# Two-layer Perceiver with cross-attention, self-attention and expert feed-forward layers

A Trainium2 kernel in raw Bass, and a series of changes to it. Each change is traced through the code, then its result is given.

The kernel runs a two-layer Perceiver on 64 query rows of width 128 against 6272 context positions, taken in `NB` = 13 chunks of up to 512 columns and `NG` = 4 groups of four heads. Each engine has its own hand-ordered program: the sync queue loads data and stacks keys, the tensor engine multiplies into the eight banks of `ps`, the scalar engine takes exponentials, the vector engine reduces maxima and normalises, and GPSIMD sets constants and scales keys. Counting semaphores order the programs against each other. Layer 1's keys begin while layer 0's cross-attention ends: chunk 0 goes through bank 7 (`k1_first`) and is squared by the vector engine, while chunks 1 to 12 go through banks 0 and 1, are counted by `k_proj`, and are squared by the scalar engine, which counts them in `k_sq`. The tensor, scalar and vector engines each walk these key steps with their own `keys_until`, up to limits held mostly in `PE_KEYS`, `ACT_KEYS`, `DVE_KEYS`, `PE_KEYS_IN_MAXIMA` and `DVE_KEYS_IN_MAXIMA`.

## The inputs

The reference program's inputs, by name, type and shape:

~~~text
x: float32 [1, 64, 128]
ctx_1024: float32 [1, 6272, 128]
L0_xattn_Wq: float32 [128, 128]
L0_xattn_bq: float32 [128]
L0_xattn_Wk: float32 [128, 128]
L0_xattn_bk: float32 [128]
L0_xattn_Wv: float32 [128, 128]
L0_xattn_bv: float32 [128]
L0_xattn_Wo: float32 [128, 128]
L0_xattn_bo: float32 [128]
L0_attn_Wq: float32 [16, 64, 128]
L0_attn_bq: float32 [16, 64]
L0_attn_Wk: float32 [16, 64, 128]
L0_attn_bk: float32 [16, 64]
L0_attn_Wv: float32 [16, 64, 128]
L0_attn_bv: float32 [16, 64]
L0_attn_proj: float32 [1024, 128]
L0_ffn_router_w: float32 [128, 8]
L0_ffn_w1: float32 [8, 128, 128]
L0_ffn_w2: float32 [8, 128, 128]
L0_ffn_shared_gate_up: float32 [128, 256]
L0_ffn_shared_down: float32 [128, 128]
L0_ffn_shared_gate_w: float32 [128, 1]
L1_xattn_Wq: float32 [128, 128]
L1_xattn_bq: float32 [128]
L1_xattn_Wk: float32 [128, 128]
L1_xattn_bk: float32 [128]
L1_xattn_Wv: float32 [128, 128]
L1_xattn_bv: float32 [128]
L1_xattn_Wp: float32 [128, 128]
L1_xattn_bp: float32 [128]
L1_xattn_q_gamma: float32 [8]
L1_xattn_q_beta: float32 [8]
L1_xattn_k_gamma: float32 [8]
L1_xattn_k_beta: float32 [8]
L1_attn_qkv_w: float32 [384, 128]
L1_attn_qkv_b: float32 [384]
L1_attn_proj_w: float32 [128, 128]
L1_attn_proj_b: float32 [128]
L1_ffn_gate_w: float32 [128, 32]
L1_ffn_shared_gate_w: float32 [128, 256]
L1_ffn_shared_up_w: float32 [128, 256]
L1_ffn_shared_down_w: float32 [256, 128]
L1_ffn_routed_gate_w: float32 [32, 128, 256]
L1_ffn_routed_up_w: float32 [32, 128, 256]
L1_ffn_routed_down_w: float32 [32, 256, 128]
~~~

## The kernel

This version passes the check below. Parts that the changes do not touch are left out, as marked.

~~~python
from contextlib import ExitStack
import numpy as np
import concourse.bass as bass
from concourse import mybir
F32 = mybir.dt.float32
F32R = mybir.dt.float32r
U32 = mybir.dt.uint32
ALU = mybir.AluOpType
ACT = mybir.ActivationFunctionType
AX = mybir.AxisListType.X
P = 128
T = 64
D = 128
S = 6272
H = 16
DH = D // H
NG = 4
HG = H // NG
GC = HG * DH
GQ = HG * T
NT = S // P
BT = 4
NB = -(-NT // BT)
CW = BT * P
AUG = DH + 1
SH = 16
SD = 64
NP_ = SH // 2
E0, E1 = 8, 32
F0, F1 = 128, 256
EW = 3 * F1
EPS = 1e-5
XSCALE = DH ** -0.5
QROWS = 3 * GC
COPIES = P // GC
KC = [(0, 2), (2, 4), (4, 7), (7, 10), (10, NB)]
CTX_PIECES = [0, 512, 1536, 3072, 4608, S]
KEYS_AHEAD = 6
WARM = 4
KEY_COPIES = (0, 1, 0)
SHIFT_ROWS = (3, 7)
HALF = P // 2
STEPS_OF_GROUP = [[0]] + [[b, b + 1] for b in range(1, NB, 2)]
PROBS = 3
MAX_BANKS = (4, 5, 7)
ACC = 6
def pair_bank(k):
    return 4 + 2 * (k % 2)
def slot_list():
    out = [("shift", 0, 0)]
    for g in range(1, NG):
        out.append(("max", g, 0))
        if g > 1:
            out.append(("shift", g - 1, 0))
        out += [("max", g, k) for k in range(1, NB)]
    return out + [("shift", NG - 1, 0)]
SLOTS = slot_list()
EARLY_SLOTS = 2
def slots_of_steps():
    out, at = [], EARLY_SLOTS
    for n in range(NG * len(STEPS_OF_GROUP)):
        front, back = (0, 2) if n == 0 else (1, 1)
        out.append(([s for s in range(at, at + front) if s < len(SLOTS)],
                    [s for s in range(at + front, at + front + back) if s < len(SLOTS)]))
        at += front + back
    return out
STEP_SLOTS = slots_of_steps()
def uses(slots):
    return sum(2 if slot[0] == "max" else 1 for slot in slots)
MADE_OF_LAYER = NB + len(SLOTS)
READS_OF_LAYER = NB + uses(SLOTS)
def bank(s, p=0):
    return MAX_BANKS[(uses(SLOTS[:s]) + p) % 3]
def made(l, s):
    return l * MADE_OF_LAYER + NB + s
def reads_before(l, s):
    return l * READS_OF_LAYER + NB + uses(SLOTS[:s])
def score_bank(B):
    g, i = B // NB % NG, B % NB
    first = B - i
    return (2 * (first % 2), 2 - 2 * (first % 2), 4)[i % 3] if g + 1 == NG else 2 * (B % 2)
def score_user(B):
    return max((b for b in range(B - B % (NG * NB), B) if score_bank(b) == score_bank(B)), default=None)
STEPS = 2 * (NB + 1)
PE_KEYS = {"drain": 3, "o": 4, "x1": 6, "yT1": 7, "scores": 10, "probs": 11, "z": 12, "proj": 15, "ln2": 17, "y": 19,
           "yT3": 20, "q1": 21, "n1": 23}
PE_KEYS_IN_MAXIMA = {1: 24, 2: 25, 3: 26, 5: STEPS}
ACT_KEYS = {"drain": 4, "scores": 7, "vs": 12, "tab": 13, "sig": 17, "ln3": 19, "var": 20}
DVE_KEYS = {"ln1": 1, "qk": 2, "turned": 3, "z": 4, "h": 5, "hT": 6, "q1": 7, "n1": 8}
DVE_KEYS_IN_MAXIMA = {0: 9, 2: 10, 4: 11, 5: 12, 6: NB}
VALUE_BANKS = (5, 6, 3, 3, 1, 0, 1, 0, 1, 0, 1, 3, 2)
VALUES_IN_MAXIMA = {1: (2,), 3: (3,), 5: (4, 5), 6: (6,), 7: (7,), 8: (8,), 9: (9,), 12: (10,)}
ONE_VAR_BANK = 10
def var_bank(c):
    return 2 if c >= ONE_VAR_BANK else 2 + c % 2
def var_user(c):
    return max((b for b in range(c) if var_bank(b) == var_bank(c)), default=None)
def v_schedule(c):
    done = [0, 0, 1, 1, 2, 2] + [2 + min(6, -(-2 * n // 3)) + max(0, 3 * (n - 8) // 4) for n in range(NB)] + [NB - LAST_V]
    at = c + KEYS_AHEAD
    return range(done[at - 1] if at else 0, done[at] if c + 1 < NB else NB - LAST_V)
LAST_V = 2
def v_bank(l, c):
    return VALUE_BANKS[c] if l else 2 + c % 2
def v_user(l, c):
    return max((b for b in range(c) if v_bank(l, b) == v_bank(l, c)), default=None)
def width(c):
    return min(CW, S - c * CW)
def tiles(i):
    return min(BT, NT - i * BT)
HE_CHUNKS = [(0, 2), (2, 8), (8, 16), (16, 24), (24, E1)]
FIRST = [("wk0", P, D), ("bk0", P, 1)]
EARLY = [("wv0", P, D), ("wq0x3", P, NG * QROWS), ("bq0x3", QROWS, NG), ("wo0", P, D)]
LATE = [("wqa", P, SH * SD), ("wka", P, SH * SD), ("wva", P, SH * SD), ("proja", P, NP_ * D),
        ("bqa", P, NP_), ("bka", P, NP_), ("bva", P, SH),
        ("w1", P, (E0 + 2) * F0), ("w2", P, E0 * D), ("sdown0", P, D), ("router0", P, E0 + 1)]
CONST = [("ident", P, P), ("avg", P, P), ("sel", P, 2 * AUG), ("headmask", P, H), ("causal", P, T), ("iota", P, E1), ("cos", T, DH), ("sin", T, DH),
         ("qgb", QROWS, 2), ("kgb", P, 2), ("x", T, D)]
ROWS = [("bv0", T, D), ("bo0", T, D), ("bv1", T, D), ("bp1", T, D), ("bproj1", T, D), ("bqkv1", T, 3 * D)]
SMALL1 = [("wv1", P, D), ("wp1", P, D), ("wproj1", P, D), ("gate1", P, E1)]
RAW1 = [("wk1", P, D), ("wq1", P, D), ("cen", P, P), ("cen3", P, NG * QROWS), ("bk1", P, 1), ("bq1x3", QROWS, NG)]
TAIL1 = [("wqkv1", P, 3 * D), ("sgu1", P, 2 * F1), ("sdown1", P, 2 * D)]
PACKS = {"first": FIRST, "early": EARLY, "late": LATE, "const": CONST, "rows": ROWS, "small1": SMALL1, "raw1": RAW1, "tail1": TAIL1}
def words(pack):
    return sum(w for _, _, w in PACKS[pack])
NEAR = (3 * S - words("tail1")) // EW
assert (E1 - NEAR) * EW <= words("first") + words("early") + words("late")
def perceiver(nc, ctxT, packs, experts, out):
    with ExitStack() as ctx:
        def sb(name, shape, dt=F32):
            return ctx.enter_context(nc.sbuf_tensor(name, shape, dt))
        def sem(name):
            return ctx.enter_context(nc.semaphore(name))
        ps = ctx.enter_context(nc.psum_tensor("ps", [P, 8, 512], F32))
        arena = sb("arena", [P, 3 * S])
        ctx_sb, khi, klo = arena[:, 0:S], arena[:, S:2 * S], arena[:, 2 * S:3 * S]
        kst = sb("kst", [P, 2, S], F32R)
        qst = sb("qst", [P, NG, GQ], F32R)
        vaug = sb("vaug", [P, NT, H, AUG])
        prob = sb("prob", [P, PROBS, BT * GQ])
        w0 = sb("w0", [P, words("first") + words("early") + words("late")])
        consts = sb("consts", [P, words("const")])
        rows = sb("rows", [T, words("rows")])
        small1 = sb("small1", [P, words("small1")])
        wk1c = sb("wk1c", [P, D])
        wq1c = sb("wq1c", [P, D])
        qgb1 = sb("qgb1", [P, 2])
        spread = sb("spread", [P, P + COPIES - 1], F32R)
        qhl = sb("qhl", [P, 2 * T], F32R)
        bk1c = sb("bk1c", [P, 1])
        bk1g = sb("bk1g", [P, 1])
        bq1c = sb("bq1c", [P, 1])
        y = sb("y", [T, D])
        yT2 = sb("yT2", [P, 2 * T])
        attT = sb("attT", [P, T])
        avsb = sb("avsb", [P, GQ])
        eps_col = sb("eps_col", [P, 1])
        mx = sb("mx", [P, 2, NB])
        mtop = sb("mtop", [P, 2])
        mhl = sb("mhl", [P, 2, GC])
        mv = sb("mv", [T, 2])
        lnv = sb("lnv", [T, 1])
        rstd = sb("rstd", [T, 1])
        stat = sb("stat", [P, 4 * 16])
        st6, idx8 = stat[0:T, 34:40], stat[:, 48:56].bitcast(U32)
        mask4 = sb("mask4", [P, HG])
        view = {}
        late_at = words("first") + words("early")
        base = {"first": (w0, 0), "early": (w0, words("first")), "late": (w0, late_at), "const": (consts, 0), "rows": (rows, 0),
                "small1": (small1, 0), "raw1": (w0, late_at),
                "tail1": (arena, NEAR * EW)}
        for pack, items in PACKS.items():
            t, at = base[pack]
            for name, r, w in items:
# ... lines 175 to 186 left out
        s1_v = sa_k[0:T, 0:H * AUG].rearrange("p (h a) -> p h a", a=AUG)
        SL = (E0 + 2) // 2
        QROW = GQ + 2 * T
        f0_sig, f0_h, f0_hT = (flat[:, k * SL * F0:(k + 1) * SL * F0] for k in range(3))
        vflat = vaug.rearrange("p t h a -> p (t h a)")
        f1_mask, f1_x, f1_h1 = (vflat[:, k * E1 * T:(k + 1) * E1 * T].rearrange("p (e q) -> p e q", e=E1) for k in range(3))
        f1_he = (f1_x, f1_h1)
        f1_u, f1_sig, f1_h = (flat[0:T, k * 2 * F1:(k + 1) * 2 * F1].rearrange("p (w f) -> p w f", w=2) for k in range(3))
        f1_hT, y2, f1_row = flat[:, 1536:1792], flat[:, 1792:1920], flat[:, 1920:1984]
        q_h, q_l = qhl[:, 0:T], qhl[:, T:2 * T]
        def query_block(h):
            r = slice(h * GC, (h + 1) * GC)
            return qst[r, :, h * T:(h + 1) * T], ps[r, 4:8, QROW:QROW + T]
        def expert(e):
            return arena[:, e * EW:(e + 1) * EW] if e < NEAR else w0[:, (e - NEAR) * EW:(e - NEAR + 1) * EW]
        in_pack = {n: sem("in_" + n) for n in PACKS}
        in_ctx = [sem(f"in_ctx{i}") for i in range(len(CTX_PIECES) - 1)]
        in_stack = [[sem(f"in_stack{s}{k}") for k in range(len(KC))] for s in range(2)]
        in_exp = [sem(f"in_exp{i}") for i in range(3)]
# ... lines 206 to 209 left out
        k_split = sem("k_split")
        k_sq = sem("k_sq")
        k_var = sem("k_var")
        k_rstd = sem("k_rstd")
        k_scaled = sem("k_scaled")
        v_proj = sem("v_proj")
# ... lines 216 to 235 left out
        def nth(tag):
            return int(tag[2:]) + 1
        def ev(name):
            if name not in once:
                once[name] = sem(name)
            return once[name]
        block = ctx.enter_context(nc.Block())
        @block.sync
        def _(sp):
            def load(pack):
                t, at = base[pack]
                rmax = max(r for _, r, _ in PACKS[pack])
                sp.dma_start(t[0:rmax, at:at + words(pack)], packs[pack][0:rmax, :]).then_inc(in_pack[pack], 16)
            def stack(l, g, k):
                G = NG * l + g
                b0, b1 = KC[k]
                a, b = b0 * CW, min(b1 * CW, S)
                sp.wait_ge(k_split, l * NB + min(b1, NB))
                if G >= 2:
                    sp.wait_ge(scores_done, NB * (G - 2) + b1)
                else:
                    sp.wait_ge(ones_set, G + 1)
                for c, low in enumerate(KEY_COPIES):
                    sp.dma_start(kst[c:P:COPIES, G % 2, a:b].bitcast(F32),
                                 (klo if low else khi)[g * GC:(g + 1) * GC, a:b]).then_inc(in_stack[G % 2][k], 16)
            def load_experts(i, e0, e1):
                t, at = (arena, e0 * EW) if e0 < NEAR else (w0, (e0 - NEAR) * EW)
                sp.dma_start(t[:, at:at + (e1 - e0) * EW], experts[:, e0 * EW:e1 * EW]).then_inc(in_exp[i], 16)
            def ctx_piece(i):
                a, b = CTX_PIECES[i], CTX_PIECES[i + 1]
                sp.dma_start(ctx_sb[:, a:b], ctxT[:, a:b]).then_inc(in_ctx[i], 16)
# ... lines 267 to 302 left out
            load_experts(2, first, NEAR)
            sp.wait_ge(ev("out_ready"), 1)
            sp.dma_start(out, x).then_inc(out_stored, 16)
            sp.wait_ge(out_stored, 16)
        @block.gpsimd
        def _(pool):
            cols = kst[:, 0, :].bitcast(F32)
            nc.gpsimd.memset(cols[:, 0:2 * S // 3], 1.0)
            pool.wait_ge(ln_y, 1)
            nc.gpsimd.memset(cols[:, 2 * S // 3:S], 1.0).then_inc(ones_set, 1)
            pool.wait_ge(ones_set, 1)
            nc.gpsimd.memset(vaug[:, :, :, DH], 1.0).then_inc(v_ones, 1)
            pool.wait_ge(v_ones, 1)
            pool.wait_ge(q_ready, 2)
            nc.gpsimd.memset(kst[:, 1, :].bitcast(F32), 1.0).then_inc(ones_set, 1)
            pool.wait_ge(ones_set, 2)
            pool.wait_ge(av_done, NG * NB)
            for p in range(2):
                nc.gpsimd.memset(qst[p * HALF:p * HALF + GC, :, p * P + T:(p + 1) * P].bitcast(F32),
                                 0.0).then_inc(ev("shift_zero"), 1)
                pool.wait_ge(ev("shift_zero"), p + 1)
            for c in range(NB):
                a, b = c * CW, c * CW + width(c)
                pool.wait_ge(k_rstd, c + 1)
                nc.gpsimd.tensor_tensor(klo[:, a:b], klo[:, a:b], khi[:, a:b], ALU.mult).then_inc(k_scaled, 1)
        @block.scalar
        def _(act):
            n = [0]
            def link(ins):
                n[0] += 1
                ins.then_inc(act_step, 1)
                act.wait_ge(act_step, n[0])
            act.dma_start(consts[:, :], packs["const"]).then_inc(in_pack["const"], 16)
            nc.scalar.preload_act_table_set("natural_log_exp_and_others")
            def v_out(l, c):
                k = tiles(c)
                act.wait_ge(v_proj, l * NB + c + 1)
                nc.scalar.activation(vaug[:, BT * c:BT * c + k, :, 0:DH],
                                     ps[:, v_bank(l, c), 0:k * D].rearrange("p (t h d) -> p t h d", t=k, h=H),
                                     ACT.Copy).then_inc(v_set, 1)
            def keys0(c):
                a, b = c * CW, c * CW + width(c)
                act.wait_ge(k_proj, c + 1)
                nc.scalar.activation(khi[:, a:b].bitcast(F32R), ps[:, c % 2, 0:width(c)], ACT.Identity,
                                     bias=view["bk0"]).then_inc(k_full, 1)
            key_step = [0]
            def keys_until(n):
                for step in range(key_step[0], n):
                    c = step // 2
                    if step == 0:
                        act.wait_ge(ev("k1_first_sq"), 1)
                        act.sem_inc(k_sq, 1)
                    if step % 2 == 0 and 1 <= c < NB:
                        a, b = c * CW, c * CW + width(c)
                        act.wait_ge(k_proj, NB + c)
                        nc.scalar.activation(klo[:, a:b], ps[:, c % 2, 0:width(c)], ACT.Identity, bias=bk1g[:, 0:1],
                                             scale=view["kgb"][:, 0:1])
                        nc.scalar.activation(khi[:, a:b], ps[:, c % 2, 0:width(c)], ACT.Square,
                                             bias=bk1c[:, 0:1]).then_inc(k_sq, 1)
                    if step % 2 and c >= 1:
                        a, b = (c - 1) * CW, (c - 1) * CW + width(c - 1)
                        act.wait_ge(k_var, c)
                        link(nc.scalar.activation(khi[:, a:b], ps[:, var_bank(c - 1), 0:b - a], ACT.Ln, bias=eps_col[:, 0:1]))
                        nc.scalar.activation(khi[:, a:b], khi[:, a:b], ACT.Exp, scale=-0.5).then_inc(k_rstd, 1)
                    key_step[0] = step + 1
            def exps(l):
                for g in range(NG):
                    for i in range(NB):
                        G = NG * l + g
                        B = G * NB + i
# ... lines 373 to 376 left out
                        nc.scalar.activation(prob[:, B % PROBS, :].rearrange("p (u c) -> p u c", u=2)[:, :, 0:w],
                                             ps[:, b0:b0 + 2, 0:w], ACT.Exp, scale=XSCALE).then_inc(exp_done, 1)
                        if g >= 1 and i == 0:
                            act.wait_ge(av_done, NB * G)
                            if G >= 2:
                                act.wait_ge(o_ready, G - 1)
                            nc.scalar.activation(avsb[:, :], ps[:, ACC, 0:GQ], ACT.Copy).then_inc(acc_copied, 1)
                        if g == 0 and i == 0:
                            for v in range(NB - LAST_V, NB):
                                v_out(l, v)
            def stack_queries(l):
                act.wait_ge(ev(f"q{l}_rows"), 1)
                for h in range(HG // 2, HG):
                    last = nc.scalar.activation(*query_block(h), ACT.Copy)
                last.then_inc(q_ready, 1)
            def norm_std(tag):
                act.wait_ge(ln_var, nth(tag))
                link(nc.scalar.activation(lnv[:, 0:1], mv[:, 1:2], ACT.Ln, bias=eps_col[0:T, 0:1]))
                nc.scalar.activation(rstd[:, 0:1], lnv[:, 0:1], ACT.Exp, scale=-0.5).then_inc(ln_std, 1)
# ... lines 396 to 459 left out
            act.wait_ge(ev("ffn1_shared"), 1)
            nc.scalar.activation(f1_sig[:, 1, :], ps[0:T, 5, 0:F1], ACT.Tanh, scale=0.5).then_inc(ev("shared_tanh"), 1)
            act.wait_ge(ev("top1_score"), 1)
            act.wait_ge(ev("ffn1_gu"), 1)
            nc.scalar.activation(f1_sig[:, 0, :], ps[0:T, 4, 0:F1], ACT.Tanh, scale=stat[0:T, 11:12]).then_inc(ev("ffn1_sig"), 1)
        @block.vector
        def _(dve):
            n = [0]
            def link(ins):
                n[0] += 1
                ins.then_inc(dve_step, 1)
                dve.wait_ge(dve_step, n[0])
            V = nc.vector
            def norm(tag, copies=1):
                link(V.bn_stats(st6[:, :], x))
                V.bn_aggr(mv[:, :], st6[:, :]).then_inc(ln_var, 1)
                dve.wait_ge(ln_var, nth(tag))
                dve.wait_ge(ln_std, nth(tag))
                V.tensor_scalar(y[:, :], x, mv[:, 0:1], rstd[:, 0:1], ALU.subtract, ALU.mult).then_inc(ln_y, 1)
                dve.wait_ge(ln_ps, nth(tag))
                V.tensor_copy(yT2[:, 0:copies * T].rearrange("p (c t) -> p c t", t=T),
                              ps[:, 7, 0:T].unsqueeze(1).to_broadcast([P, copies, T])).then_inc(ln_yT, 1)
            def stack_queries():
                for h in range(HG // 2):
                    last = V.tensor_copy(*query_block(h))
                last.then_inc(q_ready, 1)
            def max_pair(l, k):
                dve.wait_ge(max_made, l * MADE_OF_LAYER + k + 1)
                V.tensor_reduce(mx[:, :, k], ps[:, pair_bank(k):pair_bank(k) + 2, 0:width(k)], AX, ALU.max).then_inc(max_read, 1)
            def max_slot(l, s):
                kind, g, k = SLOTS[s]
                dve.wait_ge(max_made, made(l, s) + 1)
                if kind == "max":
                    for p in range(2):
                        V.reduce_max(mx[:, p, k:k + 1], ps[:, bank(s, p), 0:width(k)], AX).then_inc(max_read, 1)
                    if k == NB - 1:
                        shift(reads_before(l, s) + 2)
# ... lines 497 to 503 left out
            def shift(reads):
                dve.wait_ge(max_read, reads)
                link(V.tensor_reduce(mtop[:, :], mx[:, :, :], AX, ALU.max))
                hi, lo = (mhl[:, :, r] for r in SHIFT_ROWS)
                link(V.tensor_copy(hi.bitcast(F32R), mtop[:, :]))
                V.tensor_tensor(lo.bitcast(F32R), mtop[:, :], hi, ALU.subtract).then_inc(shift_cols, 1)
            def copy_acc(G):
                dve.wait_ge(av_done, NB * (G + 1))
                dve.wait_ge(o_ready, G)
                V.tensor_copy(avsb[:, :], ps[:, ACC, 0:GQ]).then_inc(acc_copied, 1)
            key_step = [0]
            def keys_until(n):
                for c in range(key_step[0], min(n, NB)):
                    a, b = c * CW, c * CW + width(c)
                    dve.wait_ge(k_scaled, c + 1)
                    V.tensor_scalar(khi[:, a:b].bitcast(F32R), klo[:, a:b], view["kgb"][:, 1:2], None,
                                    ALU.add).then_inc(k_full, 1)
                    dve.wait_ge(k_full, NB + c + 1)
                    V.scalar_tensor_tensor(klo[:, a:b], klo[:, a:b], view["kgb"][:, 1:2], khi[:, a:b],
                                           ALU.add, ALU.subtract).then_inc(k_split, 1)
                    key_step[0] = c + 1
            def split(c):
                a, b = c * CW, c * CW + width(c)
                dve.wait_ge(k_full, c + 1)
                V.scalar_tensor_tensor(klo[:, a:b], ps[:, c % 2, 0:width(c)], view["bk0"], khi[:, a:b],
                                       ALU.add, ALU.subtract).then_inc(k_split, 1)
            def cross(l):
                G0 = NG * l
                for k in range(NB):
                    if l == 0 and k + KEYS_AHEAD < NB:
                        split(k + KEYS_AHEAD)
                    if l == 1:
# ... lines 536 to 540 left out
                for n, (front, back) in enumerate(STEP_SLOTS):
                    g, j = divmod(n, len(STEPS_OF_GROUP))
                    for s in front + back:
                        max_slot(l, s)
                    if l == 1 and g == NG - 1 and j == 1:
                        dve.wait_ge(ev("bias1_T"), 1)
                        V.tensor_copy(attT[:, :], ps[:, 7, 0:T]).then_inc(ev("bias1_Ts"), 1)
                        link(V.tensor_tensor(x, x, view["bp1"], ALU.add))
                        dve.wait_ge(ev("bias1_out"), 1)
                        link(V.tensor_tensor(x, ps[0:T, 7, D:2 * D], x, ALU.add))
                    if l == 0 and g == NG - 1 and j == 1:
                        dve.wait_ge(ev("l1_ps"), 1)
                        V.tensor_copy(wk1c[:, :], ps[:, 7, 0:D])
# ... lines 554 to 558 left out
                        V.tensor_copy(wq1c[:, :], ps[:, 7, D + 4:2 * D + 4]).then_inc(ev("l1_weights"), 1)
                    if l == 0 and g == NG - 1 and j == 4:
                        for s in range(2):
                            for k in range(len(KC)):
                                dve.wait_ge(in_stack[s][k], 48 * 2)
                        dve.wait_ge(ev("l1_weights"), 1)
                        dve.wait_ge(ev("k1_first"), 1)
                        V.tensor_scalar(klo[:, 0:CW], ps[:, 7, 0:CW], bk1c[:, 0:1], view["kgb"][:, 0:1], ALU.add, ALU.mult)
                        link(V.tensor_scalar(khi[:, 0:CW], ps[:, 7, 0:CW], bk1c[:, 0:1], None, ALU.add))
                        V.tensor_tensor(khi[:, 0:CW], khi[:, 0:CW], khi[:, 0:CW], ALU.mult).then_inc(ev("k1_first_sq"), 1)
                copy_acc(G0 + NG - 1)
            def cross_out(l, tag, bv=None, bo=None):
                dve.wait_ge(o_ready, NG * (l + 1))
                o = ps[:, ACC, GQ:GQ + H * AUG].rearrange("p (j a) -> p j a", a=2 * AUG)
                link(V.reciprocal(stat[:, 0:8], o[:, :, DH]))
                y4 = y[:, :].rearrange("p (j u a) -> p j u a", u=2, a=DH)
                for u in range(2):
                    r = slice(64 * u, 64 * u + 64)
                    att_ins = V.tensor_tensor(y4[:, :, u, :], o[r, :, u * AUG:u * AUG + DH],
                                              stat[r, 0:8].unsqueeze(2).to_broadcast([T, 8, DH]), ALU.mult)
                if bv is not None:
                    link(att_ins)
                    V.tensor_tensor(y[:, :], y[:, :], bv, ALU.add).then_inc(ev(f"{tag}_att"), 1)
                    link(V.tensor_tensor(x, x, bo, ALU.add))
                else:
                    att_ins.then_inc(ev(f"{tag}_att"), 1)
                dve.wait_ge(ev(f"{tag}_attps"), 1)
                V.tensor_copy(attT[:, :], ps[:, 6, 0:T]).then_inc(ev(f"{tag}_attT"), 1)
                dve.wait_ge(ev(f"{tag}_proj"), 1)
                link(V.tensor_tensor(x, ps[0:T, 6, 128:256], x, ALU.add))
            def shifted_scores(tag):
                s3 = sa_s[:].rearrange("p (j k) -> p j k", k=T)
                scores3 = ps[:, 6, :].rearrange("p (j k) -> p j k", k=T)
                dve.wait_ge(ev(f"{tag}_scores"), 1)
                link(V.tensor_reduce(stat[:, 0:8], scores3, AX, ALU.max))
                V.tensor_tensor(s3, scores3, stat[:, 0:8].unsqueeze(2).to_broadcast([P, 8, T]),
                                ALU.subtract).then_inc(ev(f"{tag}_shifted"), 1)
# ... lines 596 to 598 left out
            V.memset(mhl[:, :, :], 0.0)
            link(V.memset(spread[:, :].bitcast(F32), 0.0))
            dve.wait_ge(in_pack["const"], 16)
            V.tensor_reduce(spread[:, COPIES - 1::COPIES], ident.rearrange("p (g j) -> p j g", g=NG), AX,
                            ALU.max).then_inc(ev("spread"), 1)
            V.tensor_reduce(mask4[:, :], view["headmask"].rearrange("p (g j) -> p j g", g=NG), AX, ALU.max)
            norm("ln0")
# ... lines 606 to 608 left out
            dve.wait_ge(ev("q0_ps"), 1)
            link(V.tensor_copy(q_h, ps[:, 6, GQ:GQ + T]))
            V.tensor_tensor(q_l, ps[:, 6, GQ:GQ + T], q_h.bitcast(F32), ALU.subtract).then_inc(ev("q0_n"), 1)
            dve.wait_ge(ev("q0_rows"), 1)
            stack_queries()
# ... lines 614 to 650 left out
            link(V.max(stat[:, 24:32], lg))
            V.tensor_scalar(stat[:, 8:9], stat[:, 24:25], -1.0, None, ALU.mult).then_inc(ev("ffn0_negmax"), 1)
            link(V.max_index(idx8[:, :], stat[:, 24:32], lg))
            link(V.tensor_copy(stat[:, 32:34], idx8[:, 0:2]))
# ... lines 655 to 689 left out
            link(V.tensor_scalar(q_n[:, 2 * T:3 * T], q_n[:, 0:T], qgb1[:, 0:1], qgb1[:, 1:2], ALU.mult, ALU.add))
            V.tensor_tensor(q_l, q_n[:, 2 * T:3 * T], q_h.bitcast(F32), ALU.subtract).then_inc(ev("q1_n"), 1)
            keys_until(DVE_KEYS["n1"])
            dve.wait_ge(ev("shift_zero"), 2)
# ... lines 694 to 743 left out
            dve.wait_ge(ev("top1"), 1)
            link(V.max_index(idx8[0:T, :], stat[0:T, 0:8], lg))
            V.tensor_copy(stat[0:T, 9:10], idx8[0:T, 0:1]).then_inc(ev("top1_index"), 1)
            dve.wait_ge(ev("index_row"), 1)
            link(V.tensor_copy(f1_row, ps[:, 7, 0:T]))
# ... lines 749 to 752 left out
            link(V.tensor_scalar(stat[0:T, 10:11], stat[0:T, 8:9], 0.5, 0.5, ALU.mult, ALU.add))
            V.tensor_scalar(stat[0:T, 11:12], stat[0:T, 10:11], 0.5, None, ALU.mult).then_inc(ev("top1_score"), 1)
            dve.wait_ge(ev("top1_score"), 1)
            link(V.tensor_tensor(stat[0:T, 12:13], stat[0:T, 10:11], stat[0:T, 11:12], ALU.mult))
            dve.wait_ge(ev("shared_tanh"), 1)
            V.tensor_copy(f1_u[:, 1, :], ps[T:P, 5, 0:F1])
            link(V.tensor_scalar(f1_sig[:, 1, :], f1_sig[:, 1, :], 0.5, 0.5, ALU.mult, ALU.add))
            link(V.tensor_tensor(f1_h[:, 1, :], ps[0:T, 5, 0:F1], f1_sig[:, 1, :], ALU.mult))
            V.tensor_tensor(f1_h[:, 1, :], f1_h[:, 1, :], f1_u[:, 1, :], ALU.mult).then_inc(ev("shared_h"), 1)
            EC = 8
            for c in range(E1 // EC):
                es = slice(c * EC, (c + 1) * EC)
                V.tensor_tensor(f1_mask[:, es, :], f1_row.unsqueeze(1).to_broadcast([P, EC, T]),
                                view["iota"][:, es].unsqueeze(2).to_broadcast([P, EC, T]), ALU.is_equal)
            dve.wait_ge(ev("ffn1_gu"), 1)
            link(V.tensor_copy(f1_u[:, 0, :], ps[T:P, 4, 0:F1]))
            dve.wait_ge(ev("ffn1_sig"), 1)
            link(V.scalar_tensor_tensor(f1_h[:, 0, :], ps[0:T, 4, 0:F1], stat[0:T, 12:13], f1_u[:, 0, :],
                                        ALU.mult, ALU.mult))
            V.scalar_tensor_tensor(f1_h[:, 0, :], f1_sig[:, 0, :], 1.0, f1_h[:, 0, :], ALU.add, ALU.mult).then_inc(ev("ffn1_h"), 1)
            dve.wait_ge(ev("shared_hT"), 1)
            V.tensor_copy(f1_hT[:, P:2 * P], ps[:, 6, P:2 * P]).then_inc(ev("shared_hTs"), 1)
            dve.wait_ge(ev("ffn1_hT"), 1)
            link(V.tensor_copy(f1_hT[:, 0:P], ps[:, 7, P:2 * P]))
            for a, b in HE_CHUNKS:
                for k in range(2):
                    last = V.tensor_tensor(f1_he[k][:, a:b, :], f1_mask[:, a:b, :],
                                           f1_hT[:, k * T:(k + 1) * T].unsqueeze(1).to_broadcast([P, b - a, T]), ALU.mult)
                last.then_inc(ev("ffn1_he"), 1)
            dve.wait_ge(ev("ffn1_d"), 1)
            link(V.tensor_tensor(x, ps[0:T, 5, 0:D], x, ALU.add))
            V.tensor_tensor(x, ps[T:P, 5, 0:D], x, ALU.add).then_inc(ev("out_ready"), 1)
        @block.tensor
        def _(pe):
            mm = nc.tensor.matmul
            def one(out_, lhsT, rhs, start=True, stop=True):
                return mm(out_, lhsT, rhs, start=start, stop=stop, skip_group_check=True)
            key_step = [0]
            def keys_until(n):
                for step in range(key_step[0], n):
                    c = step // 2
                    if step % 2 == 0 and 1 <= c < NB:
                        key_chunk(1, c, wk1c[:, :])
                    if step % 2 and c >= 1:
                        var_chunk(c - 1)
                    key_step[0] = step + 1
            def keep_busy(n, free=0):
                for _ in range(n):
                    one(ps[:, free, 0:2 * P], ident, view["sel"][:, 0:1].to_broadcast([P, 2 * P]))
            def yT_of(tag):
                pe.wait_ge(ln_y, nth(tag))
                nc.tensor.transpose(ps[:, 7, 0:T], y[:, :], ident[0:T, 0:T]).then_inc(ln_ps, 1)
                pe.wait_ge(ln_yT, nth(tag))
            def query_rows(l):
                pe.wait_ge(ev(f"q{l}_n"), 1)
                for c, part in enumerate((q_h, q_h, q_l)):
                    for g in range(NG):
                        r = slice(g * GC, (g + 1) * GC)
                        last = one(ps[:, 4 + g, QROW:QROW + T], spread[r, COPIES - 1 - c:COPIES - 1 - c + P], part[r, :],
                                   start=(c == 0), stop=(c == 2))
                last.then_inc(ev(f"q{l}_rows"), 1)
            def key_chunk(l, c, w):
                a, b = c * CW, c * CW + width(c)
                if l == 0:
                    for i in range(len(in_ctx)):
                        if CTX_PIECES[i] <= a < CTX_PIECES[i + 1]:
                            pe.wait_ge(in_ctx[i], 16)
                if c >= 2:
                    pe.wait_ge(k_split if l == 0 else k_sq, c - 1)
                one(ps[:, c % 2, 0:width(c)], w, ctx_sb[:, a:b]).then_inc(k_proj, 1)
            def var_chunk(c):
                a, b = c * CW, c * CW + width(c)
                pe.wait_ge(k_sq, c + 1)
                if var_user(c) is not None:
                    pe.wait_ge(k_rstd, var_user(c) + 1)
                one(ps[:, var_bank(c), 0:width(c)], view["avg"], khi[:, a:b]).then_inc(k_var, 1)
            def v_chunk(l, c, w):
                if v_user(l, c) is not None:
                    pe.wait_ge(v_set, l * NB + v_user(l, c) + 1)
                for t in range(tiles(c)):
                    a = (BT * c + t) * P
                    last = one(ps[:, v_bank(l, c), t * D:(t + 1) * D], ctx_sb[:, a:a + P], w)
                last.then_inc(v_proj, 1)
            def stack_there(G, k):
                for j, (b0, b1) in enumerate(KC):
                    if b0 == k:
                        pe.wait_ge(in_stack[G % 2][j], 48 * (G // 2 + 1))
            def half_scores(G, k, banks):
                a, b = k * CW, k * CW + width(k)
                for p in range(2):
                    r = slice(p * HALF, (p + 1) * HALF)
                    last = one(ps[:, banks[p], 0:width(k)], qst[r, G % NG, p * P:(p + 1) * P], kst[r, G % 2, a:b])
                last.then_inc(max_made, 1)
            def max_pair(l, k):
                stack_there(NG * l, k)
                if k >= 2:
                    pe.wait_ge(max_read, l * READS_OF_LAYER + k - 1)
                half_scores(NG * l, k, (pair_bank(k), pair_bank(k) + 1))
            def max_slot(l, s):
                kind, g, k = SLOTS[s]
                G = NG * l + g
# ... lines 854 to 863 left out
            def scores(G, i):
                B = NB * G + i
                if i == 0:
                    pe.wait_ge(shift_ready, 2 * (G + 1))
                if G % NG == 0 and i == 1:
                    pe.wait_ge(v_set, (G // NG + 1) * NB)
                if G % NG == 0 and i == 0:
                    pe.wait_ge(v_set, G // NG * NB + NB - LAST_V)
                elif G % NG == NG - 1 and i == 2:
                    pe.wait_ge(max_read, (G // NG + 1) * READS_OF_LAYER)
                elif score_user(B) is not None:
                    pe.wait_ge(exp_done, score_user(B) + 1)
                for t in range(tiles(i)):
# ... lines 877 to 882 left out
            def weighted(G, i):
                B = NB * G + i
                g = G % NG
                pe.wait_ge(exp_done, B + 1)
                if i == 0 and G >= 1:
                    pe.wait_ge(acc_copied, G)
                for p in range(2):
                    for t in range(tiles(i)):
                        h = HG * g + 2 * p
                        last = one(ps[32 * t:32 * t + 2 * AUG, ACC, p * P:(p + 1) * P],
                                   vaug[:, BT * i + t, h:h + 2, :].rearrange("p h a -> p (h a)"),
                                   prob[:, B % PROBS, p * BT * P + t * P:p * BT * P + (t + 1) * P],
                                   start=(i == 0 and p == 0), stop=(i == NB - 1))
                last.then_inc(av_done, 1)
            def gather(G):
                g = G % NG
                pe.wait_ge(acc_copied, G + 1)
                for p in range(2):
                    c = GQ + (2 * g + p) * 2 * AUG
                    last = one(ps[:, ACC, c:c + 2 * AUG], avsb[:, p * P:(p + 1) * P], view["sel"][:, 0:2 * AUG], start=False)
                last.then_inc(o_ready, 1)
            def cross(l, wv):
# ... lines 905 to 908 left out
                for n, (front, back) in enumerate(STEP_SLOTS):
# ... lines 910 to 913 left out
                    for G, i in here:
                        scores(G, i)
                    if n == 0:
                        for v in range(NB - LAST_V, NB):
# ... lines 918 to 924 left out
                    for G, i in before:
                        weighted(G, i)
                    if j == 1 and g >= 1:
                        gather(G0 + g - 1)
                    if l == 1 and g == NG - 1 and j == 1:
                        pe.wait_ge(max_read, 2 * READS_OF_LAYER)
                        nc.tensor.transpose(ps[:, 7, 0:T], view["bv1"], ident[0:T, 0:T]).then_inc(ev("bias1_T"), 1)
                    if l == 1 and g == NG - 1 and j == 2:
                        pe.wait_ge(ev("bias1_Ts"), 1)
                        one(ps[0:T, 7, D:2 * D], attT[:, :], view["wp1"]).then_inc(ev("bias1_out"), 1)
                    if l == 0 and g == NG - 1 and j == 1:
                        pe.wait_ge(in_pack["raw1"], 16)
                        pe.wait_ge(max_read, READS_OF_LAYER)
# ... lines 938 to 942 left out
                        one(ps[:, 7, D + 4:2 * D + 4], view["wq1"], view["cen"]).then_inc(ev("l1_ps"), 1)
                    if l == 0 and g == NG - 1 and j == 4:
                        pe.wait_ge(ev("l1_weights"), 1)
                        one(ps[:, 7, 0:CW], wk1c[:, :], ctx_sb[:, 0:CW]).then_inc(ev("k1_first"), 1)
                    before = here
                if l == 0:
                    pe.wait_ge(ev("l1_weights"), 1)
                    keys_until(PE_KEYS["drain"])
                for G, i in before:
                    weighted(G, i)
                if l == 0:
                    pe.wait_ge(ev("k1_first_sq"), 1)
                    keep_busy(1, 7)
                gather(G0 + NG - 1)
            def cross_out(w, tag, steps=0):
                keys_until(steps)
                pe.wait_ge(ev(f"{tag}_att"), 1)
                nc.tensor.transpose(ps[:, 6, 0:T], y[:, :], ident[0:T, 0:T]).then_inc(ev(f"{tag}_attps"), 1)
                pe.wait_ge(ev(f"{tag}_attT"), 1)
                one(ps[0:T, 6, 128:256], attT[:, :], w).then_inc(ev(f"{tag}_proj"), 1)
            def causal_mask(bnk, heads=4):
                one(ps[:, bnk, 0:heads * T], ident, view["causal"].unsqueeze(1).to_broadcast([P, heads, T]), stop=False)
# ... lines 965 to 982 left out
            for c in range(-KEYS_AHEAD, NB):
                if 0 < c + KEYS_AHEAD < NB:
                    key_chunk(0, c + KEYS_AHEAD, view["wk0"])
                if c == 1 - KEYS_AHEAD:
                    pe.wait_ge(ev("spread"), 1)
                    query_rows(0)
                if c == 0:
# ... lines 990 to 995 left out
            cross(0, view["wv0"])
            cross_out(view["wo0"], "x0", PE_KEYS["o"])
            keys_until(PE_KEYS["x1"])
            yT_of("ln1")
            keys_until(PE_KEYS["yT1"])
            pe.wait_ge(in_pack["late"], 16)
            for w, bnk, made_here in (("wqa", 4, "sa0_q"), ("wka", 5, "sa0_k")):
# ... lines 1003 to 1067 left out
            pe.wait_ge(ev("q1_sq"), 1)
            one(ps[:, 4, GQ + T:GQ + 2 * T], view["avg"], q_n[:, 0:T]).then_inc(ev("q1_var"), 1)
            keys_until(PE_KEYS["n1"])
            pe.wait_ge(v_set, NB + 2)
            pe.wait_ge(k_rstd, 9)
            keep_busy(2, 2)
            query_rows(1)
            keep_busy(2, 2)
            pe.wait_ge(q_ready, 4)
            for c in range(NB):
                max_pair(1, c)
                keys_until(PE_KEYS_IN_MAXIMA.get(c, 0))
                for v in VALUES_IN_MAXIMA.get(c, ()):
                    if v == 2:
                        pe.wait_ge(k_rstd, 10)
                    if v == 4:
                        pe.wait_ge(k_sq, NB)
                    v_chunk(1, v, view["wv1"])
            cross(1, view["wv1"])
# ... lines 1087 to 1152 left out
            keep_busy(2)
            pe.wait_ge(ev("ffn1_h"), 1)
            for k in range(2):
                last = nc.tensor.transpose(ps[:, 7, P + k * T:P + (k + 1) * T], f1_h[:, 0, k * P:(k + 1) * P], ident[0:T, 0:T])
# ... lines 1157 to 1169 left out
def _constants():
# ... lines 1171 to 1177 left out
    c["cen3"] = np.concatenate([np.tile(cen[:, g * GC:(g + 1) * GC], (1, 3)) for g in range(NG)], axis=1)
# ... lines 1179 to 1185 left out
    c["iota"] = np.tile(np.arange(E1, dtype=np.float32), (P, 1))
# ... lines 1187 to 1193 left out
def _blocks(w, n):
    return w.reshape(n, P, -1).transpose(1, 0, 2).reshape(P, -1)
def _layout(i):
    a = dict(_constants())
    rep = lambda v: np.broadcast_to(v[None, :], (T, v.shape[0]))
    g3 = lambda w: np.concatenate([np.tile(w[:, g * GC:(g + 1) * GC], (1, 3)) for g in range(NG)], axis=1)
    b3 = lambda b: np.tile(b.reshape(NG, GC).T, (3, 1))
# ... lines 1201 to 1207 left out
    a["bva"] = np.tile(i["L0_attn_bv"].T, (2, 1))
# ... lines 1209 to 1220 left out
    gb = np.stack([np.tile(i["L1_xattn_q_gamma"], H), np.tile(i["L1_xattn_q_beta"], H)], axis=1)
    a["qgb"] = gb[:QROWS]
    a["kgb"] = np.stack([np.tile(i["L1_xattn_k_gamma"], H), np.tile(i["L1_xattn_k_beta"], H)], axis=1)
# ... lines 1224 to 1240 left out
def kernel(**inputs):
    import concourse.bacc as _bacc
    from concourse.bass_utils import run_bass_kernel_spmd as _run
    i = {k: np.asarray(v) for k, v in inputs.items()}
    ctxT, packs, experts = _layout(i)
    arrays = {"in_ctxT": ctxT, "in_experts": experts, **{"in_" + n: a for n, a in packs.items()}}
    nc = _bacc.Bacc("TRN2", target_bir_lowering=False, num_devices=1)
    aps = {n: nc.dram_tensor(n, a.shape, mybir.dt.from_np(a.dtype), kind="ExternalInput").ap() for n, a in arrays.items()}
    out = nc.dram_tensor("out", (T, D), F32, kind="ExternalOutput").ap()
    perceiver(nc, aps["in_ctxT"], {n: aps["in_" + n] for n in packs}, aps["in_experts"], out)
    r = _run(nc, [arrays], core_ids=[0])
    return r.results[0]["out"].reshape(1, T, D)
~~~

## The check

Each version is built for the chip and then run in the instruction-level simulator with its race detector on. The run must end, and the outputs must be finite and agree with the reference within bounds. A version can fail by a data race (a PSUM bank conflict among them), a semaphore race, a deadlock, NaN or inf, wrong values, a read of memory that it has not written, or a refusal by the build. The simulator fills memory that was never written with NaN and refuses most reads of bytes that still belong to an earlier tile.

## Change 1, to the kernel above

This one passes the check and is taken as given; a later change starts from it.

~~~diff
--- before.py
+++ after.py
@@ -82,10 +82,10 @@
 def score_user(B):
     return max((b for b in range(B - B % (NG * NB), B) if score_bank(b) == score_bank(B)), default=None)
 STEPS = 2 * (NB + 1)
-PE_KEYS = {"drain": 3, "o": 4, "x1": 6, "yT1": 7, "scores": 10, "probs": 11, "z": 12, "proj": 15, "ln2": 17, "y": 19,
+PE_KEYS = {"drain": 1, "o": 3, "x1": 6, "yT1": 7, "scores": 10, "probs": 11, "z": 12, "proj": 15, "ln2": 17, "y": 19,
            "yT3": 20, "q1": 21, "n1": 23}
 PE_KEYS_IN_MAXIMA = {1: 24, 2: 25, 3: 26, 5: STEPS}
-ACT_KEYS = {"drain": 4, "scores": 7, "vs": 12, "tab": 13, "sig": 17, "ln3": 19, "var": 20}
+ACT_KEYS = {"drain": 3, "scores": 7, "vs": 12, "tab": 13, "sig": 17, "ln3": 19, "var": 20}
 DVE_KEYS = {"ln1": 1, "qk": 2, "turned": 3, "z": 4, "h": 5, "hT": 6, "q1": 7, "n1": 8}
 DVE_KEYS_IN_MAXIMA = {0: 9, 2: 10, 4: 11, 5: 12, 6: NB}
 VALUE_BANKS = (5, 6, 3, 3, 1, 0, 1, 0, 1, 0, 1, 3, 2)
@@ -145,8 +145,7 @@
         wk1c = sb("wk1c", [P, D])
         wq1c = sb("wq1c", [P, D])
         qgb1 = sb("qgb1", [P, 2])
-        spread = sb("spread", [P, P + COPIES - 1], F32R)
-        qhl = sb("qhl", [P, 2 * T], F32R)
+        spread = sb("spread", [P, P + COPIES - 1])
         bk1c = sb("bk1c", [P, 1])
         bk1g = sb("bk1g", [P, 1])
         bq1c = sb("bq1c", [P, 1])
@@ -158,11 +157,12 @@
         mx = sb("mx", [P, 2, NB])
         mtop = sb("mtop", [P, 2])
         mhl = sb("mhl", [P, 2, GC])
+        st6 = sb("st6", [T, 6])
         mv = sb("mv", [T, 2])
         lnv = sb("lnv", [T, 1])
         rstd = sb("rstd", [T, 1])
         stat = sb("stat", [P, 4 * 16])
-        st6, idx8 = stat[0:T, 34:40], stat[:, 48:56].bitcast(U32)
+        idx8 = sb("idx8", [P, 8], U32)
         mask4 = sb("mask4", [P, HG])
         view = {}
         late_at = words("first") + words("early")
@@ -193,7 +193,7 @@
         f1_he = (f1_x, f1_h1)
         f1_u, f1_sig, f1_h = (flat[0:T, k * 2 * F1:(k + 1) * 2 * F1].rearrange("p (w f) -> p w f", w=2) for k in range(3))
         f1_hT, y2, f1_row = flat[:, 1536:1792], flat[:, 1792:1920], flat[:, 1920:1984]
-        q_h, q_l = qhl[:, 0:T], qhl[:, T:2 * T]
+        q_h, q_l = q_d[:, 0:T], q_d[:, T:2 * T]
         def query_block(h):
             r = slice(h * GC, (h + 1) * GC)
             return qst[r, :, h * T:(h + 1) * T], ps[r, 4:8, QROW:QROW + T]
@@ -349,9 +349,6 @@
             def keys_until(n):
                 for step in range(key_step[0], n):
                     c = step // 2
-                    if step == 0:
-                        act.wait_ge(ev("k1_first_sq"), 1)
-                        act.sem_inc(k_sq, 1)
                     if step % 2 == 0 and 1 <= c < NB:
                         a, b = c * CW, c * CW + width(c)
                         act.wait_ge(k_proj, NB + c)
@@ -565,7 +562,7 @@
                         dve.wait_ge(ev("k1_first"), 1)
                         V.tensor_scalar(klo[:, 0:CW], ps[:, 7, 0:CW], bk1c[:, 0:1], view["kgb"][:, 0:1], ALU.add, ALU.mult)
                         link(V.tensor_scalar(khi[:, 0:CW], ps[:, 7, 0:CW], bk1c[:, 0:1], None, ALU.add))
-                        V.tensor_tensor(khi[:, 0:CW], khi[:, 0:CW], khi[:, 0:CW], ALU.mult).then_inc(ev("k1_first_sq"), 1)
+                        V.tensor_tensor(khi[:, 0:CW], khi[:, 0:CW], khi[:, 0:CW], ALU.mult).then_inc(k_sq, 1)
                 copy_acc(G0 + NG - 1)
             def cross_out(l, tag, bv=None, bo=None):
                 dve.wait_ge(o_ready, NG * (l + 1))
@@ -951,7 +948,7 @@
                 for G, i in before:
                     weighted(G, i)
                 if l == 0:
-                    pe.wait_ge(ev("k1_first_sq"), 1)
+                    pe.wait_ge(k_sq, 1)
                     keep_busy(1, 7)
                 gather(G0 + NG - 1)
             def cross_out(w, tag, steps=0):
~~~

## Change 2, to the kernel above

~~~diff
--- before.py
+++ after.py
@@ -349,9 +349,6 @@
             def keys_until(n):
                 for step in range(key_step[0], n):
                     c = step // 2
-                    if step == 0:
-                        act.wait_ge(ev("k1_first_sq"), 1)
-                        act.sem_inc(k_sq, 1)
                     if step % 2 == 0 and 1 <= c < NB:
                         a, b = c * CW, c * CW + width(c)
                         act.wait_ge(k_proj, NB + c)
@@ -951,7 +948,7 @@
                 for G, i in before:
                     weighted(G, i)
                 if l == 0:
-                    pe.wait_ge(ev("k1_first_sq"), 1)
+                    pe.wait_ge(k_sq, 1)
                     keep_busy(1, 7)
                 gather(G0 + NG - 1)
             def cross_out(w, tag, steps=0):
~~~

The change removes the scalar engine's wait on `k1_first_sq` and its `sem_inc` of `k_sq`, and makes the tensor engine wait on `k_sq` before `keep_busy(1, 7)`. Two things are to be checked: whether `k_sq` still reaches `NB` for the last `var_chunk`, and whether `k_sq` at 1 implies that the vector engine's reads of PSUM bank 7 are done.

With the relay gone, `k_sq` is raised only by the scalar engine's `ACT.Square` for c = 1 to 12, twelve times. The vector engine's square of chunk 0 raises `k1_first_sq`, on which no printed line now waits. `var_chunk(12)`, at step 27, asks for 13 and would never start. That step belongs to layer 1; the new wait is met earlier, at the end of layer 0.

There `keys_until(PE_KEYS["drain"])` has run steps 0 to 2 and issued `key_chunk(1, 1, ...)`, taking `k_proj` to 14. This releases the scalar engine's step 2, whose square takes `k_sq` to 1. Nothing on that path waits for the vector engine's two `tensor_scalar` reads of `ps[:, 7, 0:CW]`; the tensor engine's `l1_weights` wait covers only vector work in front of them.

So `pe.wait_ge(k_sq, 1)` can pass while bank 7 is being read, and `keep_busy(1, 7)` writes that bank on all 128 partitions. The Trainium skill's page "PSUM — Partial Sum Buffer" states that the hardware does not arbitrate such an overlap and that the reader mostly gets wrong data.

Verdict: it fails with a data race.

Result: the version failed with a data race.

~~~text
PsumBankConflict: PSUM bank conflict (core 0): PE WRITE(ps) and the earlier DVE READ(ps) both use PSUM bank 7, partitions 0-31, and nothing orders them: the earlier instruction is DVE instruction #148 and engine PE is only synchronized with DVE instructions through #146. Two engines may not access one 2048-byte PSUM bank within the same 32-partition quadrant at the same time, reads included and whether or not their bytes overlap (here partitions 0-127 on DVE and 0-127 on PE): the bank is one single-ported RAM per partition and the hardware does not arbitrate. On trn2 the NEFF runs to completion and NRT reports TRAINIUM_NC_ERROR_TYPE_PSUM_COLLISION (NRT_EXEC_COMPLETED_WITH_ERR, code 1004), a colliding read can return corrupted data and a colliding Activation or DVE write is mostly dropped; measured for every pairing of a PE write, an Activation read or write and a DVE read or write in one block, clean across quadrants and across banks. Order the two with a semaphore wait, or put them on different banks. (neuron-cc's scheduler fences such pairs, in a pass concourse does not run; Tile serializes the accesses to each PSUM bank.)
[cut]
~~~

## Change 3, to the kernel above

~~~diff
--- before.py
+++ after.py
@@ -349,9 +349,6 @@
             def keys_until(n):
                 for step in range(key_step[0], n):
                     c = step // 2
-                    if step == 0:
-                        act.wait_ge(ev("k1_first_sq"), 1)
-                        act.sem_inc(k_sq, 1)
                     if step % 2 == 0 and 1 <= c < NB:
                         a, b = c * CW, c * CW + width(c)
                         act.wait_ge(k_proj, NB + c)
@@ -565,7 +562,7 @@
                         dve.wait_ge(ev("k1_first"), 1)
                         V.tensor_scalar(klo[:, 0:CW], ps[:, 7, 0:CW], bk1c[:, 0:1], view["kgb"][:, 0:1], ALU.add, ALU.mult)
                         link(V.tensor_scalar(khi[:, 0:CW], ps[:, 7, 0:CW], bk1c[:, 0:1], None, ALU.add))
-                        V.tensor_tensor(khi[:, 0:CW], khi[:, 0:CW], khi[:, 0:CW], ALU.mult).then_inc(ev("k1_first_sq"), 1)
+                        V.tensor_tensor(khi[:, 0:CW], khi[:, 0:CW], khi[:, 0:CW], ALU.mult).then_inc(k_sq, 1)
                 copy_acc(G0 + NG - 1)
             def cross_out(l, tag, bv=None, bo=None):
                 dve.wait_ge(o_ready, NG * (l + 1))
@@ -951,7 +948,7 @@
                 for G, i in before:
                     weighted(G, i)
                 if l == 0:
-                    pe.wait_ge(ev("k1_first_sq"), 1)
+                    pe.wait_ge(k_sq, 1)
                     keep_busy(1, 7)
                 gather(G0 + NG - 1)
             def cross_out(w, tag, steps=0):
~~~

The change drops `k1_first_sq`: the vector engine's first key square increments `k_sq` directly, the scalar engine's relay is removed, and the tensor engine waits on `k_sq` before `keep_busy(1, 7)`. Two things are to be checked: whether the vector engine's `k_sq` increment is ordered before the scalar engine's first one, and whether `k_sq` at 1 implies that chunk 0's square is complete.

The scalar engine's first increment of `k_sq` is now its `ACT.Square` for c = 1, at step 2, behind `act.wait_ge(k_proj, NB + c)`, which is 14. Layer 0 leaves `k_proj` at 13. The fourteenth increment comes from `key_chunk(1, 1, ...)`, which the tensor engine issues in `keys_until(PE_KEYS["drain"])`, steps 0 to 2. For c = 1 that function has no `k_sq` wait, and `l1_weights` was raised before the vector engine's work on chunk 0. The vector square and the scalar square are therefore unordered.

The tensor engine's `pe.wait_ge(k_sq, 1)` comes after that `key_chunk`. It asks for one increment, and either engine's can be the first. If the scalar square of chunk 1 arrives first, the wait can pass while the vector engine is still reading `ps[:, 7, 0:CW]`, and `keep_busy(1, 7)` writes into bank 7 under it. A count of 1 does not say whose square it is: a race on the semaphore itself.

Verdict: it fails with a semaphore race.

Result: the version failed with a semaphore race.

~~~text
SemaphoreRace: Activation (I-564) increments semaphore 131:k_sq from 1 to 2 and is not ordered after PE (I-2917)'s wait for it >= 1, which can be met by DVE (I-1159) (incremented it to 1) and also by this update: on hardware the wait may pass after either.
~~~

## Change 4, on top of change 1

~~~diff
--- before.py
+++ after.py
@@ -145,7 +145,8 @@
         wk1c = sb("wk1c", [P, D])
         wq1c = sb("wq1c", [P, D])
         qgb1 = sb("qgb1", [P, 2])
-        spread = sb("spread", [P, P + COPIES - 1])
+        spread = sb("spread", [P, P + COPIES - 1], F32R)
+        qhl = sb("qhl", [P, 2 * T], F32R)
         bk1c = sb("bk1c", [P, 1])
         bk1g = sb("bk1g", [P, 1])
         bq1c = sb("bq1c", [P, 1])
@@ -157,12 +158,11 @@
         mx = sb("mx", [P, 2, NB])
         mtop = sb("mtop", [P, 2])
         mhl = sb("mhl", [P, 2, GC])
-        st6 = sb("st6", [T, 6])
         mv = sb("mv", [T, 2])
         lnv = sb("lnv", [T, 1])
         rstd = sb("rstd", [T, 1])
         stat = sb("stat", [P, 4 * 16])
-        idx8 = sb("idx8", [P, 8], U32)
+        st6, idx8 = stat[0:T, 34:40], stat[:, 48:56].bitcast(U32)
         mask4 = sb("mask4", [P, HG])
         view = {}
         late_at = words("first") + words("early")
@@ -193,7 +193,7 @@
         f1_he = (f1_x, f1_h1)
         f1_u, f1_sig, f1_h = (flat[0:T, k * 2 * F1:(k + 1) * 2 * F1].rearrange("p (w f) -> p w f", w=2) for k in range(3))
         f1_hT, y2, f1_row = flat[:, 1536:1792], flat[:, 1792:1920], flat[:, 1920:1984]
-        q_h, q_l = q_d[:, 0:T], q_d[:, T:2 * T]
+        q_h, q_l = qhl[:, 0:T], qhl[:, T:2 * T]
         def query_block(h):
             r = slice(h * GC, (h + 1) * GC)
             return qst[r, :, h * T:(h + 1) * T], ps[r, 4:8, QROW:QROW + T]
~~~

The change makes `spread` F32R again, holds `q_h` and `q_l` in a separate F32R buffer `qhl` instead of `q_d`, and places `st6` and `idx8` inside `stat`. Two things are to be checked: whether the columns of `stat` given to `st6` and `idx8` hold no other live value, and whether all operands of the `query_rows` matmuls are written and read consistently as F32R.

`stat` has 64 columns. `st6` takes columns 34 to 39 of rows 0 to 63, and `idx8` takes columns 48 to 55 as U32 words of the same four bytes. The printed uses of `stat` are columns 0 to 12, 24 to 31 for the `V.max` output, and 32 to 33 for `stat[:, 32:34]`. None meets the two ranges, and the first kernel, which passes, has both views at the same columns. In `norm` a `link` stands between `bn_stats` writing `st6` and `bn_aggr` reading it, and in both printed uses a `link` stands between `max_index` writing `idx8` and the copy out of it.

`query_rows` multiplies slices of `spread` by slices of `q_h` or `q_l`, and both tensors are now declared F32R. `spread` is cleared with 0.0 through a `bitcast(F32)`; after a `link`, `tensor_reduce` writes its 32 columns 3, 7, ..., 127 as F32R, and raises the `spread` event on which the tensor engine waits. `q_h` is written as F32R and linked before the subtraction that writes `q_l` as F32R and raises `q0_n`. `qhl` is a buffer of its own, and `q0_rows` holds the vector engine until layer 0's reads are done.

Verdict: it passes the check.

Result: the version passed the check.
